# A change to a kernel

A Trainium2 kernel in Tile for eight cores. Each change is traced through the code before it is run; then its result is given, and at the end why.

## The inputs

From the reference program:

~~~python
kernel_name = 'mk_metaformer_d1_conv_nchw256_r2_8085ef'
_drawn_inputs = setup_float32
def setup_float32(seed: int=0):
    np.random.seed(seed)
    _w = jnp.asarray
    def _rec_inputs():
        import jax
        import jax.numpy as jnp
        _gk = jax.random.key(0)
        x = -0.0005153 + 1.001 * jax.random.normal(jax.random.fold_in(_gk, 1), (4, 128, 56, 56), jnp.float32)
        return x
    x = _rec_inputs()
    def _L0_conv_setup():
        import jax, jax.numpy as jnp
        import numpy as np
        B, C, G, K, S, P, R = (4, 128, 16, 7, 1, 3, 4)
        H = W = 56
        key = jax.random.key(0)
        k1, k2, k3 = jax.random.split(key, 3)
        x = jax.random.normal(k1, (B, C, H, W), jnp.float32)
        reduce_w = jax.random.normal(k2, (C // R, C), jnp.float32) * 0.05
        reduce_b = jnp.zeros((C // R,), jnp.float32)
        span_w = jax.random.normal(k3, (K * K * G, C // R), jnp.float32) * 0.05
        span_b = jnp.zeros((K * K * G,), jnp.float32)
        return {'x': x, 'reduce_w': reduce_w, 'reduce_b': reduce_b, 'span_w': span_w, 'span_b': span_b}
    _L0_conv_all = _L0_conv_setup()
    _L0_conv_in = {k: v for k, v in _L0_conv_all.items() if k in ('reduce_w', 'reduce_b', 'span_w', 'span_b')}
    del _L0_conv_all
    def _L0_ffn_setup():
        import jax, jax.numpy as jnp
        import numpy as np
        N_EXPERTS = 8
        TOP_K = 2
        key = jax.random.key(0)
        ks = jax.random.split(key, 5)
        B, T, C, E, H = (8, 1024, 128, 8, 341)
        scale = 1.0 / np.sqrt(C)
        return {'x': jax.random.normal(ks[0], (B, T, C), dtype=jnp.float32), 'router_w': jax.random.normal(ks[1], (E, C), dtype=jnp.float32) * scale, 'w1': jax.random.normal(ks[2], (E, H, C), dtype=jnp.float32) * scale, 'w2': jax.random.normal(ks[3], (E, C, H), dtype=jnp.float32) * (1.0 / np.sqrt(H)), 'w3': jax.random.normal(ks[4], (E, H, C), dtype=jnp.float32) * scale}
    _L0_ffn_all = _L0_ffn_setup()
    _L0_ffn_in = {k: v for k, v in _L0_ffn_all.items() if k in ('router_w', 'w1', 'w2', 'w3')}
    del _L0_ffn_all
    return {'x': x, 'L0_conv_reduce_w': _L0_conv_in['reduce_w'], 'L0_conv_reduce_b': _L0_conv_in['reduce_b'], 'L0_conv_span_w': _L0_conv_in['span_w'], 'L0_conv_span_b': _L0_conv_in['span_b'], 'L0_ffn_router_w': _L0_ffn_in['router_w'], 'L0_ffn_w1': _L0_ffn_in['w1'], 'L0_ffn_w2': _L0_ffn_in['w2'], 'L0_ffn_w3': _L0_ffn_in['w3']}
def setup_float32(seed=0):
    import zlib
    import numpy as np
    out = dict(_drawn_inputs(seed))
    spreads = {'L0_conv_reduce_b': (0.0, 0.1), 'L0_conv_span_b': (0.0, 0.1)}
    factors = {}
    for name, (base, spread) in spreads.items():
        noise = np.random.default_rng([zlib.crc32(name.encode()), seed]).standard_normal(out[name].shape)
        drawn = base * np.exp(spread * noise) if base else spread * noise
        out[name] = jnp.asarray(drawn.astype(out[name].dtype))
    for name, factor in factors.items():
        out[name] = (out[name] * factor).astype(out[name].dtype)
    return out
def setup_inputs():
    return {k: jnp.asarray(v).astype(jnp.bfloat16) for k, v in setup_float32(0).items()}
~~~

## The kernel

This version passes the check below.

~~~python
from contextlib import ExitStack
import concourse.bass as bass
from concourse import mybir
from concourse.kernels.custom_comms.operand import get_peer_info
from concourse.libnrt import ArmIdentity
DT = mybir.dt
AF = mybir.ActivationFunctionType
ALU = mybir.AluOpType
AX = mybir.AxisListType
BF, F32, F16 = DT.bfloat16, DT.float32, DT.float16
C, W, NE, HH = 128, 56, 8, 341
HC = 114
TOK = 784
CAP = 288
NS = NE * CAP
GC = 768
YP = 786
GA = 5
NA, NB = GA * CAP, (NE - GA) * CAP
MAGIC = 12582912.0
NT, TP = 7, 112
def input_shard_spec():
    return {"x": (("core_a", "core_b"), None, None, None)}
def kernel(tc, ins, outs):
    nc = tc.nc
    x = ins["x"]
    rw, rb = ins["L0_conv_reduce_w"], ins["L0_conv_reduce_b"]
    sw, sbias = ins["L0_conv_span_w"], ins["L0_conv_span_b"]
    wr, w1, w2, w3 = (ins["L0_ffn_" + n] for n in ("router_w", "w1", "w2", "w3"))
    out = outs[0]
    load = {"A": 0.0, "D": 0.0}
    EN = mybir.EngineType
    def evac(o, i, cols, eng=None):
        ca, cd = cols / 1.2 + 60, cols / 0.96 + 70
        if eng is None:
            eng = "A" if load["A"] + ca <= load["D"] + cd else "D"
        load[eng] += ca if eng == "A" else cd
        if eng == "A":
            nc.scalar.activation(o, i, AF.Copy)
        else:
            nc.vector.tensor_copy(o, i)
    def merge(a, b, na=1, nb=1):
        live = [a, b]
        while live[0] is not None or live[1] is not None:
            for i, n in ((0, na), (1, nb)):
                for _ in range(n):
                    if live[i] is not None and next(live[i], "end") == "end":
                        live[i] = None
    def limit(g, n):
        for _ in range(n):
            yield next(g)
    def chain(*gens):
        for g in gens:
            yield from g
    def merge_gen(a, b):
        live = [a, b]
        while live:
            for g in list(live):
                if next(g, "end") == "end":
                    live.remove(g)
            yield
    def run(g):
        for _ in g:
            pass
    with ExitStack() as es:
        cst = es.enter_context(tc.tile_pool(name="cst", bufs=1))
        wk = es.enter_context(tc.tile_pool(name="wk", bufs=2))
        psp = es.enter_context(tc.tile_pool(name="psp", bufs=8, space=bass.MemoryType.PSUM))
        def pst(shape, dtype=F32, name="ps"):
            return psp.tile(shape, dtype, name=name, tag="ps")
        order = lambda: tc.manual_schedule(engines={EN.PE, EN.Activation, EN.DVE, EN.Pool, EN.SP})
        xb = cst.tile([128, 34, W], BF, name="xb")
        idn = cst.tile([128, 128], BF, name="idn")
        eps6 = cst.tile([128, 1], F32, name="eps6")
        cen = cst.tile([128, 128], BF, name="cen")
        onesm = cst.tile([128, 128], BF, name="onesm")
        rwn = cst.tile([32, 128], BF, name="rwn")
        spn = cst.tile([98, 8, 97], BF, name="spn")
        sbn = cst.tile([8, 98], BF, name="sbn")
        hrow = cst.tile([1, 33], BF, name="hrow")
        rwT = cst.tile([128, 97], BF, name="rwT")
        wrn = cst.tile([8, 128], BF, name="wrn")
        w1n = cst.tile([HC, NE, 3, 128], BF, name="w1n", tag="s0")
        w3n = cst.tile([HC, NE, 3, 128], BF, name="w3n", tag="s1")
        w2n = cst.tile([128, NE, HH], BF, name="w2n", tag="s2")
        xn = cst.tile([128, 34, W], BF, name="xn")
        xw = cst.tile([128, 6, 34, 16], BF, name="xw", tag="s4")
        spd = cst.tile([97, 8, 160], BF, name="spd")
        def startup():
            nc.scalar.preload_act_table_set("natural_log_exp_and_others")
            pid = nc.sync.partition_id()
            hb = pid & 1
            nc.vector.memset(xb[:, 0:3, :], 0.0)
            nc.vector.memset(xb[:, 31:34, :], 0.0)
            nc.sync.dma_start(out=xb[:, bass.ds(3 - hb * 3, 31), :], in_=x[0, :, bass.ds(hb * 25, 31), :])
            nc.gpsimd.memset(idn[:], 0.0)
            nc.gpsimd.affine_select(out=idn[:], in_=idn[:], pattern=[[-1, 128]], compare_op=ALU.not_equal, fill=1.0, base=0, channel_multiplier=1)
            nc.vector.memset(eps6[:], 1e-6)
            nc.vector.tensor_scalar(cen[:], idn[:], -1.0 / 128, None, op0=ALU.add)
            nc.vector.memset(onesm[:], 1.0 / 128)
            swv = sw[:, :].rearrange("(k p) r -> p k r", p=98)
            nc.scalar.dma_start(out=spn[:, :, 0:32], in_=swv)
            nc.scalar.dma_start(out=spn[:, :, 64:96], in_=swv)
            nc.scalar.dma_start(out=rwn[:], in_=rw[:, :])
            nc.scalar.dma_start(out=sbn[:], in_=sbias[:].rearrange("(k n) -> k n", k=8))
            nc.scalar.dma_start(out=hrow[:, 0:32], in_=rb[:].rearrange("(o n) -> o n", o=1))
            nc.scalar.dma_start(out=wrn[:], in_=wr[:, :])
            nc.vector.memset(spn[:, :, 32:64], 0.0)
            nc.vector.memset(hrow[:, 32:33], 1.0)
            nc.vector.memset(rwT[:], 0.0)
            for k in range(3):
                n = min(HC, HH - k * HC)
                nc.sync.dma_start(out=w1n[0:n, :, k, :], in_=w1[:, k * HC:k * HC + n, :].rearrange("e h c -> h e c"))
                nc.sync.dma_start(out=w3n[0:n, :, k, :], in_=w3[:, k * HC:k * HC + n, :].rearrange("e h c -> h e c"))
            nc.sync.dma_start(out=w2n[:], in_=w2[:, :, :].rearrange("e c h -> c e h"))
            nc.vector.memset(xw[:, 0, :, 0:3], 0.0)
            nc.vector.memset(xw[:, 5, :, 9:16], 0.0)
            nc.vector.memset(spd[:], 0.0)
        mhalf = cst.tile([TP, NT], F32, name="mhalf")
        nc.vector.memset(mhalf[:], -0.5)
        e4 = cst.tile([128, 4, 128], BF, name="e4")
        ce4 = cst.tile([128, 4, 128], BF, name="ce4")
        rs = cst.tile([128, 4], F32, name="rs")
        wrT = cst.tile([128, 8], BF, name="wrT")
        hbias = cst.tile([97, 1], F32, name="hbias")
        def table():
            nc.scalar.preload_act_table_set("silu_and_others")
            load["A"] += 1300
            yield
        def masks():
            pt = pst([128, 8], BF)
            nc.tensor.transpose(pt[:], wrn[:], idn[0:8, 0:8])
            nc.vector.tensor_copy(wrT[:], pt[:])
            nc.vector.memset(e4[:], 0.0)
            yield
            for g in range(4):
                v = lambda t: t.rearrange("p (j g e) -> p g j e", g=4, e=8)[:, g]
                nc.vector.tensor_copy(v(e4[:, g, :]), v(idn[:]))
            yield
            nc.vector.tensor_reduce(rs[:], e4[:], axis=AX.X, op=ALU.add)
            nc.vector.tensor_scalar(rs[:], rs[:], 1.0 / 128, None, op0=ALU.mult)
            yield
            for g in range(4):
                nc.vector.tensor_scalar(ce4[:, g, :], e4[:, g, :], rs[:, g:g + 1], None, op0=ALU.subtract)
            yield
            load["D"] += 2500
        K = {}
        def band(shape, dtype, pattern, fills, name, fill0=0.0):
            t = cst.tile(shape, dtype, name=name)
            nc.gpsimd.memset(t[:], fill0)
            for base, cm, op, fill in fills:
                nc.gpsimd.affine_select(out=t[:], in_=t[:], pattern=pattern, compare_op=op, fill=fill, base=base, channel_multiplier=cm)
            K[name] = t
        def routing_consts():
            for t in every:
                nc.gpsimd.memset(t[:], 0.0)
                yield
            band([TP, TP], BF, [[1, TP]], [(0, -1, ALU.is_gt, 0.0)], "ltri", 1.0)
            K["ones1"] = cst.tile([TP, TP], BF, name="ones1")
            nc.gpsimd.memset(K["ones1"][:], 1.0)
            yield
            K["eoff"] = cst.tile([1, NT, NE], BF, name="eoff")
            for e in range(NE):
                nc.gpsimd.memset(K["eoff"][:, :, e:e + 1], float(e * CAP - 1024))
            K["tie"] = cst.tile([TP, NE], F32, name="tie")
            for e in range(NE):
                nc.gpsimd.memset(K["tie"][:, e:e + 1], 1.0 + e * 2.0 ** -20)
            yield
            io = cst.tile([TP, 144, 2 * NT], DT.int32, name="io", tag="s3")
            nc.gpsimd.iota(io[:], pattern=[[1, 144], [0, 2 * NT]], base=0, channel_multiplier=0)
            yield
            K["ia"] = cst.tile([TP, 144, 2 * NT], F16, name="ia")
            nc.gpsimd.tensor_copy(K["ia"][:], io[:])
            yield
            K["ib"] = cst.tile([TP, 16, 2 * NT], F16, name="ib")
            nc.gpsimd.tensor_scalar(K["ib"][:], K["ia"][:, 0:16, :], -1024.0, None, op0=ALU.add)
            tki = cst.tile([TP, 2, NT], DT.int32, name="tki")
            nc.gpsimd.iota(tki[:], pattern=[[0, 2], [TP, NT]], base=0, channel_multiplier=1)
            K["tk"] = cst.tile([TP, 2 * NT], F16, name="tk")
            nc.gpsimd.tensor_copy(K["tk"][:], tki[:].rearrange("p a b -> p (a b)"))
            yield
            band([16, 8, 16], F16, [[0, 8], [-1, 16]], [(0, 1, ALU.not_equal, 1.0)], "rep")
            yield
            band([TP, 8, 16], F16, [[0, 8], [-1, 16]], [(-16 * k, 1, ALU.not_equal, 1.0) for k in range(7)], "b16")
            yield
            band([TP, NT], F32, [[-16, NT]], [(0, 1, ALU.is_ge, 0.0)], "m7", 1.0)
            nc.gpsimd.affine_select(out=K["m7"][:], in_=K["m7"][:], pattern=[[16, NT]], compare_op=ALU.is_ge, fill=0.0, base=15, channel_multiplier=-1)
            yield
        def conv_weights():
            yield
            pt = pst([128, 32], BF)
            nc.tensor.transpose(pt[:], rwn[:], idn[0:32, 0:32])
            for c in (0, 64):
                nc.vector.tensor_copy(rwT[:, c:c + 32], pt[:])
            nc.vector.memset(hbias[:], 0.0)
            ph = pst([97, 1])
            for c in (0, 64):
                nc.tensor.matmul(ph[c:c + 33], lhsT=hrow[:], rhs=idn[0:1, 0:1], start=True, stop=True)
                nc.vector.tensor_copy(hbias[c:c + 33], ph[c:c + 33])
            yield
            pt = pst([98, 8], BF)
            nc.tensor.transpose(pt[:], sbn[:], idn[0:8, 0:8])
            for c in (32, 96):
                nc.vector.tensor_copy(spn[:, :, c], pt[:])
            yield
            pt = pst([97, 8, 98], BF)
            for k in range(8):
                nc.tensor.transpose(pt[:, k, :], spn[:, k, :], idn[0:98, 0:98])
            for b, o in ((0, 0), (64, 49)):
                dst = lambda p0, p1: spd[p0:p1, :, 32:144].rearrange("p k (y q) -> p k y q", q=16)[:, :, :, 0:7]
                for kk in range(8):
                    nc.vector.tensor_copy(dst(b, b + 33)[:, kk], pt[b:b + 33, kk, o:o + 49].rearrange("p (y q) -> p y q", q=7))
                    if kk % 4 == 3:
                        yield
        def ln(r0, r1):
            n = (r1 - r0) * W
            xc = pst([128, 7 * W])
            nc.tensor.matmul(xc[:, 0:n], lhsT=cen[:], rhs=xb[:, r0:r1, :].rearrange("p a b -> p (a b)"), start=True, stop=True)
            sq = wk.tile([128, 7 * W], BF, name="sq")
            nc.scalar.activation(sq[:, 0:n], xc[:, 0:n], AF.Square)
            yield
            va = pst([128, 7 * W])
            nc.tensor.matmul(va[:, 0:n], lhsT=onesm[:], rhs=sq[:, 0:n], start=True, stop=True)
            lg = wk.tile([128, 7 * W], F32, name="ln")
            nc.scalar.activation(lg[:, 0:n], va[:, 0:n], AF.Ln, bias=eps6[:, 0:1])
            nc.scalar.activation(lg[:, 0:n], lg[:, 0:n], AF.Exp, scale=-0.5)
            yield
            xnf = xn[:, r0:r1, :].rearrange("p a b -> p (a b)")
            nc.vector.tensor_tensor(xnf, in0=xc[:, 0:n], in1=lg[:, 0:n], op=ALU.mult)
            nc.gpsimd.tensor_copy(xw[:, 0, r0:r1, 3:16], xn[:, r0:r1, 0:13])
            for tx in range(1, 5):
                (nc.vector if tx < 3 else nc.gpsimd).tensor_copy(xw[:, tx, r0:r1, :], xn[:, r0:r1, 10 * tx - 3:10 * tx + 13])
            nc.gpsimd.tensor_copy(xw[:, 5, r0:r1, 0:9], xn[:, r0:r1, 47:56])
            load["A"] += 1500
            load["D"] += 1000
            yield
        w1T = cst.tile([128, NE, 3, HC], BF, name="w1T")
        w3T = cst.tile([128, NE, 3, HC], BF, name="w3T")
        w2T = cst.tile([HC, NE, 3, 128], BF, name="w2T")
        def weight_prep():
            for e in range(NE):
                for wn, wT in ((w1n, w1T), (w3n, w3T)):
                    pt = pst([128, 3, HC], BF)
                    for k in range(3):
                        n = min(HC, HH - k * HC)
                        nc.tensor.transpose(pt[:, k, 0:n], wn[0:n, e, k, :], idn[0:n, 0:n])
                    evac(wT[:, e].rearrange("p a b -> p (a b)")[:, 0:HH], pt[:].rearrange("p a b -> p (a b)")[:, 0:HH], HH)
                    yield
                pt = pst([HC, 3, 128], BF)
                for k in range(3):
                    n = min(HC, HH - k * HC)
                    nc.tensor.transpose(pt[0:n, k, :], w2n[:, e, k * HC:k * HC + n], idn[:])
                evac(w2T[0:HC, e, 0:2, :], pt[0:HC, 0:2, :], 256)
                evac(w2T[0:HC - 1, e, 2, :], pt[0:HC - 1, 2, :], 128)
                yield
        def conv(hf, res):
            r0 = 14 * hf
            h = wk.tile([97, 14, 60], BF, name="h")
            nc.gpsimd.memset(h[:, :, 56:60], 0.0)
            for k in range(2):
                ph = pst([97, 7 * W])
                nc.tensor.matmul(ph[:], lhsT=rwT[:], rhs=xn[:, r0 + 3 + 7 * k:r0 + 10 + 7 * k, :].rearrange("p a b -> p (a b)"), start=True, stop=True)
                nc.scalar.activation(h[:, 7 * k:7 * k + 7, 0:W], ph[:].rearrange("p (a b) -> p a b", b=W), AF.Identity, bias=hbias[:, 0:1])
                load["A"] += 400
                yield
            xt = wk.tile([128, 42, 128], BF, name="xt", bufs=1)
            B4 = [wk.tile([128, 4, 20, 42], BF, name="B", bufs=4) for _ in range(4)]
            def windows(i):
                t0, t1 = 8 * i, min(42, 8 * i + 8)
                pt = pst([128, 8, 128], BF)
                for t in range(t0, t1):
                    tx, ty = t // 7, t % 7
                    nc.tensor.transpose(pt[:, t - t0, :], xw[:, tx, r0 + 2 * ty:r0 + 2 * ty + 8, :].rearrange("p a b -> p (a b)"), idn[:])
                evac(xt[:, t0:t1, :], pt[:, 0:t1 - t0, :], (t1 - t0) * 128)
            for gp in range(8):
                for dy in range(2):
                    pb = [pst([128, 10, 42]) for _ in range(2)]
                    for dx in range(10):
                        for o in range(2):
                            p = 64 * o
                            st = 16 + (1 - dy) * 16 - dx
                            rhs = h[p:p + 33, dy:14:2, dx:60:10].rearrange("p y t -> p t y")
                            nc.tensor.matmul(pb[o][:, dx, :], lhsT=spd[p:p + 33, gp, st:st + 128], rhs=rhs, start=True, stop=True)
                    for o in range(2):
                        evac(B4[gp // 2][:, 2 * (gp % 2) + o, 10 * dy:10 * dy + 10, :], pb[o][:], 420)
                    yield
                if 1 <= gp < 7:
                    windows(gp - 1)
                    yield
            ur = wk.tile([128, 7, 8, W], BF, name="ur", bufs=1)
            for ty in range(7):
                pu = pst([128, 8, 60])
                for tx in range(6):
                    t = tx * 7 + ty
                    nd = 10 if tx < 5 else 6
                    for j in range(4):
                        rhs = B4[j][:, :, :, t].rearrange("p g (y d) -> p (g y) d", y=2)[:, :, 0:nd]
                        nc.tensor.matmul(pu[32 * j:32 * j + 32, :, 10 * tx:10 * tx + nd], lhsT=xt[:, t, 32 * j:32 * j + 32], rhs=rhs, start=True, stop=True, tile_position=(0, 32 * j))
                evac(ur[:, ty], pu[:, :, 0:W], 448)
                yield
            for msk, ident in ((ce4, cen), (e4, idn)):
                parts = []
                for y0, y1 in ((0, 4), (4, 7)):
                    n = (y1 - y0) * 112
                    p = pst([128, 448])
                    for g in range(4):
                        nc.tensor.matmul(p[:, 0:n], lhsT=msk[:, g, :], rhs=ur[:, y0:y1, 2 * g:2 * g + 2, :].rearrange("p a b w -> p a (b w)"), start=(g == 0), stop=False)
                    nc.tensor.matmul(p[:, 0:n], lhsT=ident[:], rhs=xb[:, r0 + 3 + 2 * y0:r0 + 3 + 2 * y1, :].rearrange("p a b -> p (a b)"), start=False, stop=True)
                    parts.append((y0 * 112, n, p))
                    yield
                res.append(parts)
        def small(n=130):
            load["D"] += n
        def front(hf, res, F):
            TC, T = res
            ones1 = K["ones1"]
            bc = lambda t: t.unsqueeze(2).to_broadcast([TP, NT, NE])
            flat = lambda t: t.rearrange("p a b -> p (a b)")
            flat2 = lambda t: t.rearrange("p j a b -> p j (a b)")
            two = lambda t: flat(t).unsqueeze(1).to_broadcast([TP, 2, NT * NE])
            t_bf = F["t_bf"] = wk.tile([128, TOK], BF, name="t_bf")
            sq = wk.tile([128, TOK], BF, name="sq2")
            hi = wk.tile([128, TOK], BF, name="hi")
            lo = wk.tile([128, TOK], BF, name="lo")
            for (o, n, p) in TC:
                nc.scalar.activation(sq[:, o:o + n], p[:, 0:n], AF.Square)
                nc.vector.tensor_copy(hi[:, o:o + n], p[:, 0:n])
                load["A"] += n / 1.2 + 60
                yield
                nc.vector.tensor_tensor(lo[:, o:o + n], in0=p[:, 0:n], in1=hi[:, o:o + n], op=ALU.subtract)
                load["D"] += 2 * n / 0.96 + 130
            pv = pst([TP, NT])
            for k in range(NT):
                s = slice(k * TP, k * TP + TP)
                nc.tensor.matmul(pv[:, k:k + 1], lhsT=sq[:, s], rhs=onesm[:, 0:1], start=True, stop=True)
            ve = wk.tile([TP, NT], F32, name="ve")
            nc.vector.tensor_scalar(ve[:], pv[:], 1e-5, None, op0=ALU.add)
            rstd = wk.tile([TP, NT], F32, name="rstd")
            nc.gpsimd.tensor_tensor(rstd[:], in0=ve[:], in1=mhalf[:], op=ALU.pow)
            rstb = wk.tile([TP, NT], BF, name="rstb")
            nc.gpsimd.tensor_copy(rstb[:], rstd[:])
            yield
            pl = pst([TP, NT, NE])
            for k in range(NT):
                s = slice(k * TP, k * TP + TP)
                nc.tensor.matmul(pl[:, k, :], lhsT=hi[:, s], rhs=wrT[:], start=True, stop=False)
                nc.tensor.matmul(pl[:, k, :], lhsT=lo[:, s], rhs=wrT[:], start=False, stop=True)
            for (o, n, p) in T:
                evac(t_bf[:, o:o + n], p[:, 0:n], n, "A")
            yield
            m1 = wk.tile([TP, NT], F32, name="m1")
            nc.vector.tensor_reduce(m1[:], pl[:], axis=AX.X, op=ALU.max)
            small()
            yield
            d = wk.tile([TP, NT, NE], F32, name="d")
            nc.vector.tensor_tensor(d[:], in0=pl[:], in1=bc(m1[:]), op=ALU.subtract)
            small()
            yield
            yield
            nc.vector.tensor_tensor(d[:], in0=d[:], in1=bc(rstd[:]), op=ALU.mult)
            small()
            yield
            dp = wk.tile([TP, NT, NE], F32, name="dp")
            nc.vector.scalar_tensor_tensor(dp[:], in0=d[:], scalar=1.0, in1=K["tie"][:].unsqueeze(1).to_broadcast([TP, NT, NE]), op0=ALU.subtract, op1=ALU.mult)
            th = wk.tile([TP, NT, NE], F32, name="th")
            nc.scalar.activation(th[:], d[:], AF.Tanh, scale=0.5)
            small()
            yield
            nc.vector.tensor_reduce(m1[:], dp[:], axis=AX.X, op=ALU.max)
            pb = [pst([128, 4, TP]) for _ in range(2)]
            for k in range(NT):
                nc.tensor.matmul(pb[k // 4][:, k % 4, :], lhsT=rstb[:, k:k + 1].to_broadcast([TP, 128]), rhs=idn[0:TP, 0:TP], start=True, stop=True)
            small()
            yield
            k12 = wk.tile([TP, 2, NT, NE], F32, name="k12")
            nc.vector.tensor_tensor(k12[:, 0], in0=dp[:], in1=bc(m1[:]), op=ALU.is_equal)
            den = wk.tile([TP, NT, NE], F32, name="den")
            nc.vector.tensor_scalar(den[:], th[:], -1.0, 1.0, op0=ALU.mult, op1=ALU.add)
            small(230)
            yield
            d2 = wk.tile([TP, NT, NE], F32, name="d2")
            nc.vector.scalar_tensor_tensor(d2[:], in0=k12[:, 0], scalar=-1e30, in1=dp[:], op0=ALU.mult, op1=ALU.add)
            nc.vector.reciprocal(den[:], den[:])
            small(550)
            yield
            m2 = wk.tile([TP, NT], F32, name="m2")
            nc.vector.tensor_reduce(m2[:], d2[:], axis=AX.X, op=ALU.max)
            ex = wk.tile([TP, NT, NE], F32, name="ex")
            nc.vector.scalar_tensor_tensor(ex[:], in0=th[:], scalar=1.0, in1=den[:], op0=ALU.add, op1=ALU.mult)
            small(260)
            yield
            sel = wk.tile([TP, NT, NE], BF, name="sel")
            nc.vector.tensor_tensor(sel[:], in0=dp[:], in1=bc(m2[:]), op=ALU.is_ge)
            tn = F["tn"] = wk.tile([128, TOK], BF, name="tn")
            nc.vector.tensor_tensor(tn[:, 0:448], in0=hi[:, 0:448], in1=flat(pb[0][:]), op=ALU.mult)
            small(660)
            yield
            pp = pst([TP, NT, NE])
            ppf, self_ = flat(pp[:]), flat(sel[:])
            nc.tensor.matmul(ppf, lhsT=K["ltri"][:], rhs=self_, start=True, stop=False)
            nc.tensor.matmul(ppf, lhsT=ones1[0:1, :], rhs=flat(K["eoff"][:]), start=False, stop=False)
            for k in range(1, NT):
                nc.tensor.matmul(ppf[:, k * NE:], lhsT=ones1[:], rhs=self_[:, 0:(NT - k) * NE], start=False, stop=(k == NT - 1))
            pc = pst([TP, NE])
            for k in range(NT):
                nc.tensor.matmul(pc[:], lhsT=ones1[:], rhs=sel[:, k, :], start=(k == 0), stop=(k == NT - 1))
            nc.vector.tensor_tensor(k12[:, 1], in0=sel[:], in1=k12[:, 0], op=ALU.subtract)
            nc.vector.tensor_tensor(tn[:, 448:784], in0=hi[:, 448:784], in1=flat(pb[1][:, 0:3, :]), op=ALU.mult)
            small(550)
            yield
            sp_ = wk.tile([TP, 2, NT, NE], F32, name="sp_")
            nc.vector.tensor_tensor(flat2(sp_[:]), in0=ppf.unsqueeze(1).to_broadcast([TP, 2, NT * NE]), in1=flat2(k12[:]), op=ALU.mult)
            z = wk.tile([TP, NT], F32, name="z")
            nc.vector.tensor_reduce(z[:], ex[:], axis=AX.X, op=ALU.add)
            small(310)
            yield
            s12 = wk.tile([TP, 2 * NT], F32, name="s12")
            nc.vector.tensor_reduce(s12[:], sp_[:].rearrange("p j a b -> p (j a) b"), axis=AX.X, op=ALU.add)
            ge = wk.tile([TP, 2, NT, NE], F32, name="ge")
            nc.vector.tensor_tensor(flat2(ge[:]), in0=two(ex[:]), in1=flat2(k12[:]), op=ALU.mult)
            small(370)
            yield
            sa = wk.tile([TP, 2 * NT], F32, name="sa")
            nc.vector.tensor_scalar(sa[:], s12[:], -7.5, 1.0 / 16, op0=ALU.add, op1=ALU.mult)
            g12 = wk.tile([TP, 2, NT], F32, name="g12")
            nc.vector.tensor_reduce(g12[:], ge[:], axis=AX.X, op=ALU.add)
            small(260)
            yield
            nc.vector.tensor_scalar(sa[:], sa[:], MAGIC, None, op0=ALU.add)
            gs = wk.tile([TP, NT], F32, name="gs")
            nc.vector.tensor_tensor(gs[:], in0=g12[:, 0], in1=g12[:, 1], op=ALU.add)
            small(160)
            yield
            sa16 = wk.tile([TP, 2 * NT], F16, name="sa16")
            nc.vector.tensor_scalar(sa16[:], sa[:], MAGIC - 64.0, None, op0=ALU.subtract)
            nc.vector.scalar_tensor_tensor(gs[:], in0=z[:], scalar=1e-9, in1=gs[:], op0=ALU.mult, op1=ALU.add)
            small(160)
            yield
            sb16 = wk.tile([TP, 2 * NT], F16, name="sb16")
            nc.vector.scalar_tensor_tensor(sb16[:], in0=sa16[:], scalar=-16.0, in1=s12[:], op0=ALU.mult, op1=ALU.add)
            oa = wk.tile([TP, 144, 2 * NT], F16, name="oa", bufs=1)
            nc.vector.tensor_tensor(oa[:], in0=K["ia"][:], in1=sa16[:].unsqueeze(1).to_broadcast([TP, 144, 2 * NT]), op=ALU.is_equal)
            small(1200)
            yield
            ob = wk.tile([TP, 16, 2 * NT], F16, name="ob")
            nc.vector.tensor_tensor(ob[:], in0=K["ib"][:], in1=sb16[:].unsqueeze(1).to_broadcast([TP, 16, 2 * NT]), op=ALU.is_equal)
            nc.vector.tensor_reduce(F["mxc"][:, hf:hf + 1], pc[:], axis=AX.X, op=ALU.max)
            nc.vector.tensor_tensor(ob[:], in0=ob[:], in1=K["tk"][:].unsqueeze(1).to_broadcast([TP, 16, 2 * NT]), op=ALU.mult)
            small(470)
            yield
            r12 = wk.tile([TP, 2 * NT, NT], F16, name="r12")
            nc.vector.scalar_tensor_tensor(r12[:], in0=s12[:].unsqueeze(2).to_broadcast([TP, 2 * NT, NT]), scalar=float(NS - 1 - 1024), in1=K["m7"][:].unsqueeze(1).to_broadcast([TP, 2 * NT, NT]), op0=ALU.min, op1=ALU.mult)
            nc.vector.reciprocal(gs[:], gs[:])
            small(280)
            yield
            pi = pst([16, 144])
            for j in range(2 * NT):
                nc.tensor.matmul(pi[:], lhsT=ob[:, :, j], rhs=oa[:, :, j], start=(j == 0), stop=(j == 2 * NT - 1))
            ok = wk.tile([TP, 2], F32, name="ok")
            nc.vector.tensor_scalar(ok[:, 0:1], F["mxc"][:, hf:hf + 1], float(CAP), None, op0=ALU.is_le)
            nc.vector.tensor_scalar(ok[:, 1:2], F["mxc"][:, hf:hf + 1], float(CAP), None, op0=ALU.is_gt)
            small(160)
            yield
            ix16 = wk.tile([16, 144], F16, name="ix16")
            nc.vector.tensor_copy(ix16[:], pi[:])
            small(220)
            yield
            pr = pst([128, 144])
            nc.tensor.matmul(pr[:], lhsT=flat(K["rep"][:]), rhs=ix16[:], start=True, stop=True)
            pq = pst([128, 2, 49])
            nc.tensor.matmul(flat(pq[:]), lhsT=flat(K["b16"][:]), rhs=flat(r12[:]), start=True, stop=True)
            gix = F["gix"] = wk.tile([128, 144], DT.uint16, name="gix")
            nc.vector.tensor_copy(gix[:], pr[:])
            xg = F["xg"] = cst.tile([128, NS], BF, name=f"xg{hf}", tag=f"s{hf}")
            for k in range(3):
                nc.gpsimd.indirect_copy(xg[:, k * GC:(k + 1) * GC], tn[:], gix[:, k * 48:k * 48 + 48], i_know_this_is_slow=True)
            small(220)
            yield
            yix = F["yix"] = wk.tile([128, 2, 2, 50], DT.uint16, name="yix")
            nc.gpsimd.memset(yix[:], 0)
            nc.vector.tensor_scalar(yix[:, 0, :, 0:49], pq[:], 1024.0, float(NA), op0=ALU.add, op1=ALU.min)
            nc.vector.tensor_scalar(yix[:, 1, :, 0:49], pq[:], 1024.0 - NA + 1, 0.0, op0=ALU.add, op1=ALU.max)
            gb = F["gb"] = wk.tile([TP, 2, NT], BF, name="gb")
            nc.vector.scalar_tensor_tensor(gb[:], in0=g12[:], scalar=ok[:, 0:1], in1=gs[:].unsqueeze(1).to_broadcast([TP, 2, NT]), op0=ALU.mult, op1=ALU.mult)
            small(400)
            ge1 = wk.tile([TP, NT, NE], F32, name="ge1")
            nc.gpsimd.tensor_tensor(ge1[:], in0=ge[:, 0], in1=ge[:, 1], op=ALU.add)
            nc.gpsimd.tensor_tensor(ge1[:], in0=ge1[:], in1=bc(gs[:]), op=ALU.mult)
            gt = F["gt"] = wk.tile([TP, NT, NE], BF, name="gt")
            nc.gpsimd.tensor_scalar(gt[:], ge1[:], ok[:, 1:2], None, op0=ALU.mult)
        def ffn(hf, F):
            xg, gb = F["xg"], F["gb"]
            ya_, yb_ = F["ya"] = cst.tile([128, NA + 1], BF, name=f"ya{hf}"), cst.tile([128, NB + 1], BF, name=f"yb{hf}")
            nc.vector.memset(ya_[:, NA:NA + 1], 0.0)
            nc.vector.memset(yb_[:, 0:1], 0.0)
            F["yg"] = {}
            F["gbc"] = gbc = cst.tile([128, 2, TOK], BF, name=f"gbc{hf}", tag=("s2", "s3")[hf])
            todo = []
            pys = {}
            def second(e, k, hh):
                m = min(HC, HH - k * HC)
                if k == 0:
                    pys[e] = pst([128, CAP])
                nc.tensor.matmul(pys[e][:], lhsT=w2T[0:m, e, k, :], rhs=hh[0:m], start=(k == 0), stop=(k == 2))
                if k == 2:
                    dst = ya_[:, e * CAP:e * CAP + CAP] if e < GA else yb_[:, 1 + (e - GA) * CAP:1 + (e - GA) * CAP + CAP]
                    evac(dst, pys.pop(e)[:], CAP)
                    if e in (GA - 1, NE - 1):
                        gather(e // GA if e < NE - 1 else 1)
            def gather(g):
                for j in range(2):
                    yg = cst.tile([128, YP], BF, name=f"yg{g}{j}")
                    nc.gpsimd.indirect_copy(yg[:], (ya_, yb_)[g][:], F["yix"][:, g, j, :], i_know_this_is_slow=True)
                    F["yg"][g, j] = yg
            for e in range(NE):
                se = slice(e * CAP, e * CAP + CAP)
                for k in range(3):
                    m = min(HC, HH - k * HC)
                    p1 = pst([HC, CAP])
                    p3 = pst([HC, CAP])
                    nc.tensor.matmul(p1[0:m], lhsT=w1T[:, e, k, 0:m], rhs=xg[:, se], start=True, stop=True)
                    nc.tensor.matmul(p3[0:m], lhsT=w3T[:, e, k, 0:m], rhs=xg[:, se], start=True, stop=True)
                    sl = wk.tile([HC, CAP], BF, name="sl", bufs=3)
                    nc.scalar.activation(sl[0:m], p1[0:m], AF.Silu)
                    load["A"] += 300
                    hh = wk.tile([HC, CAP], BF, name="hh", bufs=5)
                    nc.vector.tensor_tensor(hh[0:m], in0=sl[0:m], in1=p3[0:m], op=ALU.mult)
                    load["D"] += 370
                    todo.append((e, k, hh))
                    if len(todo) > 3:
                        second(*todo.pop(0))
                    if e in (1, 2) and k < 2:
                        j, (k0, k1_) = e - 1, ((0, 4), (4, 7))[k]
                        p = pst([128, 4, TP])
                        for kk in range(k0, k1_):
                            nc.tensor.matmul(p[:, kk - k0, :], lhsT=gb[:, j, kk:kk + 1].to_broadcast([TP, 128]), rhs=idn[0:TP, 0:TP], start=True, stop=True)
                        n = (k1_ - k0) * TP
                        evac(gbc[:, j, k0 * TP:k1_ * TP], p[:, 0:k1_ - k0, :].rearrange("p a b -> p (a b)"), n)
                    yield
            while todo:
                second(*todo.pop(0))
                yield
        def combine(hf, F, o_sb, lag):
            po = [pst([128, 392]) for _ in range(2)]
            for i in range(2):
                nc.tensor.matmul(po[i][:], lhsT=idn[:], rhs=F["t_bf"][:, 392 * i:392 * i + 392], start=True, stop=False)
            for g, j in ((0, 0), (0, 1), (1, 0), (1, 1)):
                yg = F["yg"][g, j]
                ym = wk.tile([128, TOK], BF, name="ym")
                nc.vector.tensor_tensor(ym[:], in0=yg[:, 0:TOK], in1=F["gbc"][:, j, :], op=ALU.mult)
                load["D"] += 480
                for _ in range(lag):
                    yield
                for i in range(2):
                    nc.tensor.matmul(po[i][:], lhsT=idn[:], rhs=ym[:, 392 * i:392 * i + 392], start=False, stop=(g == 1 and j == 1))
            nc.scalar.activation(o_sb[:, 0:392], po[0][:], AF.Copy)
            nc.vector.tensor_copy(o_sb[:, 392:784], po[1][:])
        def ffn_dense():
            acc = cst.tile([128, 2, TOK], F32, name="acc", tag="s4")
            nc.vector.memset(acc[:], 0.0)
            with tc.For_i(0, NE, 1) as e:
                we = bass.ds(e, 1)
                for hf in range(2):
                    tn, gt = F[hf]["tn"], F[hf]["gt"]
                    for k0, k1_ in ((0, 4), (4, 7)):
                        n = (k1_ - k0) * TP
                        s = slice(k0 * TP, k1_ * TP)
                        pg = pst([128, 4, TP])
                        for k in range(k0, k1_):
                            nc.tensor.matmul(pg[:, k - k0, :], lhsT=gt[:, k, we].to_broadcast([TP, 128]), rhs=idn[0:TP, 0:TP], start=True, stop=True)
                        tg = cst.tile([128, 448], BF, name="tg")
                        nc.vector.tensor_tensor(tg[:, 0:n], in0=tn[:, s], in1=pg[:].rearrange("p a b -> p (a b)")[:, 0:n], op=ALU.mult)
                        py = pst([128, 448])
                        for k in range(3):
                            m = min(HC, HH - k * HC)
                            p1 = pst([HC, 448])
                            p3 = pst([HC, 448])
                            nc.tensor.matmul(p1[0:m, 0:n], lhsT=w1T[:, we, k, 0:m], rhs=tn[:, s], start=True, stop=True)
                            nc.tensor.matmul(p3[0:m, 0:n], lhsT=w3T[:, we, k, 0:m], rhs=tg[:, 0:n], start=True, stop=True)
                            sl = cst.tile([HC, 448], BF, name="dsl")
                            nc.scalar.activation(sl[0:m, 0:n], p1[0:m, 0:n], AF.Silu)
                            hh = cst.tile([HC, 448], BF, name="dhh")
                            nc.vector.tensor_tensor(hh[0:m, 0:n], in0=sl[0:m, 0:n], in1=p3[0:m, 0:n], op=ALU.mult)
                            nc.tensor.matmul(py[:, 0:n], lhsT=w2T[0:m, we, k, :], rhs=hh[0:m, 0:n], start=(k == 0), stop=(k == 2))
                        nc.vector.tensor_tensor(acc[:, hf, s], in0=acc[:, hf, s], in1=py[:, 0:n], op=ALU.add)
            for hf in range(2):
                t_bf = F[hf]["t_bf"]
                nc.vector.tensor_tensor(t_bf[:], in0=t_bf[:], in1=acc[:, hf], op=ALU.add)
        every = [cst.tile([128, 8, TOK], BF, name=f"every{i}") for i in range(2)]
        PA = {(a.node_id_4, a.logical): a.pa for a in (ArmIdentity(k, n=512) for k in range(512))}
        mine = [cst.tile([128, TOK], BF, name=f"mine{i}") for i in range(2)]
        mxc = cst.tile([TP, 2], DT.int32, name="mxc")
        F = [{"mxc": mxc}, {"mxc": mxc}]
        R = [[], []]
        def send(cc, hf):
            for arm in tc.SwitchCoreId([EN.Pool], n=512):
                rank = arm.logical % 8
                root = PA[arm.node_id_4, arm.logical - rank]
                if rank:
                    to = get_peer_info(arm.pa, root)
                    cc.remote_dma(every[hf][:, rank, :], mine[hf][:], remote_sem=cc.sems[4 * hf + rank // 2], pid=to.peer_pid, routing_id=to.peer_routing_id, dma_engine_mask=to.peer_dma_mask)
                else:
                    if hf == 0:
                        cc.wait_entry_barrier(synchronizes=[every[hf][:]])
                    for b in range(4):
                        inc = sum(bin(get_peer_info(PA[arm.node_id_4, arm.logical + r], root).peer_dma_mask).count("1") for r in range(max(1, 2 * b), 2 * b + 2))
                        cc.wait_inc(cc.sems[4 * hf + b], inc, acquire=[every[hf][:, max(1, 2 * b):2 * b + 2, :]])
            o_hf = lambda b, r: out[b].rearrange("c (h y) w -> c h (y w)", h=2)[:, r, hf * TOK:hf * TOK + TOK]
            nc.sync.dma_start(out=o_hf(0, 0), in_=mine[hf][:])
            nc.sync.dma_start(out=o_hf(0, 1), in_=every[hf][:, 1, :])
            for b in range(1, 4):
                eng = nc.scalar if b == 2 and hf == 1 else nc.sync
                eng.dma_start(
                    out=out[b].rearrange("c (h y) w -> c h (y w)", h=2)[:, :, hf * TOK:hf * TOK + TOK],
                    in_=every[hf][:, 2 * b:2 * b + 2, :],
                )
        with order():
            startup()
            merge(merge_gen(merge_gen(ln(0, 7), ln(7, 14)), ln(14, 20)), conv_weights())
            merge(conv(0, R[0]), chain(ln(20, 27), ln(27, 34), table(), masks(), merge_gen(weight_prep(), routing_consts())), 1, 1)
            late = lambda f, *a: (yield from f(*a))
            g0 = chain(late(front, 0, R[0], F[0]), late(ffn, 0, F[0]))
            for _ in merge_gen(conv(1, R[1]), limit(g0, 36)):
                pass
            merge(late(front, 1, R[1], F[1]), g0, 1, 1)
            mxa = cst.tile([TP, 1], DT.int32, name="mxa")
            nc.vector.tensor_reduce(mxa[:], mxc[:], axis=AX.X, op=ALU.max)
        rv = nc.values_load(mxa[0:1, 0:1], min_val=0, max_val=2 * TOK)
        with tc.If(rv > CAP, preferred_fallthrough_block=False):
            ffn_dense()
        g1 = ffn(1, F[1])
        with tc.collective(replica_groups=[list(range(8))], shared_outs=[t[:] for t in every], sems=8) as cc:
            with order():
                for _ in range(4):
                    next(g1)
                for _ in combine(0, F[0], mine[0], 2):
                    next(g1)
            send(cc, 0)
            with order():
                run(g1)
                run(combine(1, F[1], mine[1], 0))
            send(cc, 1)
~~~

## The check

Each version is built for the chip and then run in the instruction-level simulator with its race detector on. The run must end, and the outputs must be finite and agree with the reference within bounds. A version can fail by a data race, a semaphore race, a deadlock, NaN or inf, wrong values, a read of memory that it has not written, or a refusal by the build. The simulator fills memory that was never written with NaN and refuses most reads of bytes that still belong to an earlier tile. Tile gives a tile its slot at its first write; tiles of one tag take their slots in the order in which the code first writes them, while other ready work may be reordered; a deadlock over slots is found when the kernel is built.

## Change 1, to the kernel above

~~~diff
--- before.py
+++ after.py
@@ -172,14 +172,14 @@
             K["ia"] = cst.tile([TP, 144, 2 * NT], F16, name="ia")
             nc.gpsimd.tensor_copy(K["ia"][:], io[:])
             yield
-            K["ib"] = cst.tile([TP, 16, 2 * NT], F16, name="ib")
-            nc.gpsimd.tensor_scalar(K["ib"][:], K["ia"][:, 0:16, :], -1024.0, None, op0=ALU.add)
+            K["ib"] = cst.tile([TP, 32, 2 * NT], F16, name="ib")
+            nc.gpsimd.tensor_scalar(K["ib"][:], K["ia"][:, 0:32, :], -1024.0, None, op0=ALU.add)
             tki = cst.tile([TP, 2, NT], DT.int32, name="tki")
             nc.gpsimd.iota(tki[:], pattern=[[0, 2], [TP, NT]], base=0, channel_multiplier=1)
             K["tk"] = cst.tile([TP, 2 * NT], F16, name="tk")
             nc.gpsimd.tensor_copy(K["tk"][:], tki[:].rearrange("p a b -> p (a b)"))
             yield
-            band([16, 8, 16], F16, [[0, 8], [-1, 16]], [(0, 1, ALU.not_equal, 1.0)], "rep")
+            band([128, 8, 16], F16, [[0, 8], [-1, 16]], [(-32 * k, 1, ALU.not_equal, 1.0) for k in range(4)], "rep")
             yield
             band([TP, 8, 16], F16, [[0, 8], [-1, 16]], [(-16 * k, 1, ALU.not_equal, 1.0) for k in range(7)], "b16")
             yield
@@ -253,9 +253,10 @@
                 evac(w2T[0:HC, e, 0:2, :], pt[0:HC, 0:2, :], 256)
                 evac(w2T[0:HC - 1, e, 2, :], pt[0:HC - 1, 2, :], 128)
                 yield
-        def conv(hf, res):
+        hs = {}
+        def reduce_h(hf):
             r0 = 14 * hf
-            h = wk.tile([97, 14, 60], BF, name="h")
+            h = hs[hf] = wk.tile([97, 14, 60], BF, name="h")
             nc.gpsimd.memset(h[:, :, 56:60], 0.0)
             for k in range(2):
                 ph = pst([97, 7 * W])
@@ -263,6 +264,9 @@
                 nc.scalar.activation(h[:, 7 * k:7 * k + 7, 0:W], ph[:].rearrange("p (a b) -> p a b", b=W), AF.Identity, bias=hbias[:, 0:1])
                 load["A"] += 400
                 yield
+        def conv(hf, res):
+            r0 = 14 * hf
+            h = hs[hf]
             xt = wk.tile([128, 42, 128], BF, name="xt", bufs=1)
             B4 = [wk.tile([128, 4, 20, 42], BF, name="B", bufs=4) for _ in range(4)]
             def windows(i):
@@ -318,6 +322,8 @@
             flat = lambda t: t.rearrange("p a b -> p (a b)")
             flat2 = lambda t: t.rearrange("p j a b -> p j (a b)")
             two = lambda t: flat(t).unsqueeze(1).to_broadcast([TP, 2, NT * NE])
+            yix = F["yix"] = wk.tile([128, 2, 2, 50], DT.uint16, name="yix")
+            nc.gpsimd.memset(yix[:], 0)
             t_bf = F["t_bf"] = wk.tile([128, TOK], BF, name="t_bf")
             sq = wk.tile([128, TOK], BF, name="sq2")
             hi = wk.tile([128, TOK], BF, name="hi")
@@ -442,10 +448,10 @@
             nc.vector.tensor_tensor(oa[:], in0=K["ia"][:], in1=sa16[:].unsqueeze(1).to_broadcast([TP, 144, 2 * NT]), op=ALU.is_equal)
             small(1200)
             yield
-            ob = wk.tile([TP, 16, 2 * NT], F16, name="ob")
-            nc.vector.tensor_tensor(ob[:], in0=K["ib"][:], in1=sb16[:].unsqueeze(1).to_broadcast([TP, 16, 2 * NT]), op=ALU.is_equal)
+            ob = wk.tile([TP, 32, 2 * NT], F16, name="ob")
+            nc.vector.tensor_tensor(ob[:], in0=K["ib"][:], in1=sb16[:].unsqueeze(1).to_broadcast([TP, 32, 2 * NT]), op=ALU.is_equal)
             nc.vector.tensor_reduce(F["mxc"][:, hf:hf + 1], pc[:], axis=AX.X, op=ALU.max)
-            nc.vector.tensor_tensor(ob[:], in0=ob[:], in1=K["tk"][:].unsqueeze(1).to_broadcast([TP, 16, 2 * NT]), op=ALU.mult)
+            nc.vector.tensor_tensor(ob[:], in0=ob[:], in1=K["tk"][:].unsqueeze(1).to_broadcast([TP, 32, 2 * NT]), op=ALU.mult)
             small(470)
             yield
             r12 = wk.tile([TP, 2 * NT, NT], F16, name="r12")
@@ -453,15 +459,16 @@
             nc.vector.reciprocal(gs[:], gs[:])
             small(280)
             yield
-            pi = pst([16, 144])
+            pi = pst([128, 144])
             for j in range(2 * NT):
-                nc.tensor.matmul(pi[:], lhsT=ob[:, :, j], rhs=oa[:, :, j], start=(j == 0), stop=(j == 2 * NT - 1))
+                c = j % 4
+                nc.tensor.matmul(pi[32 * c:32 * c + 32, :], lhsT=ob[:, :, j], rhs=oa[:, :, j], start=(j < 4), stop=(j >= 2 * NT - 4), tile_position=(0, 32 * c))
             ok = wk.tile([TP, 2], F32, name="ok")
             nc.vector.tensor_scalar(ok[:, 0:1], F["mxc"][:, hf:hf + 1], float(CAP), None, op0=ALU.is_le)
             nc.vector.tensor_scalar(ok[:, 1:2], F["mxc"][:, hf:hf + 1], float(CAP), None, op0=ALU.is_gt)
             small(160)
             yield
-            ix16 = wk.tile([16, 144], F16, name="ix16")
+            ix16 = wk.tile([128, 144], F16, name="ix16")
             nc.vector.tensor_copy(ix16[:], pi[:])
             small(220)
             yield
@@ -476,8 +483,7 @@
                 nc.gpsimd.indirect_copy(xg[:, k * GC:(k + 1) * GC], tn[:], gix[:, k * 48:k * 48 + 48], i_know_this_is_slow=True)
             small(220)
             yield
-            yix = F["yix"] = wk.tile([128, 2, 2, 50], DT.uint16, name="yix")
-            nc.gpsimd.memset(yix[:], 0)
+            yix = F["yix"]
             nc.vector.tensor_scalar(yix[:, 0, :, 0:49], pq[:], 1024.0, float(NA), op0=ALU.add, op1=ALU.min)
             nc.vector.tensor_scalar(yix[:, 1, :, 0:49], pq[:], 1024.0 - NA + 1, 0.0, op0=ALU.add, op1=ALU.max)
             gb = F["gb"] = wk.tile([TP, 2, NT], BF, name="gb")
@@ -617,22 +623,29 @@
         with order():
             startup()
             merge(merge_gen(merge_gen(ln(0, 7), ln(7, 14)), ln(14, 20)), conv_weights())
-            merge(conv(0, R[0]), chain(ln(20, 27), ln(27, 34), table(), masks(), merge_gen(weight_prep(), routing_consts())), 1, 1)
+            run(reduce_h(0))
+            merge(conv(0, R[0]), chain(ln(20, 27), ln(27, 34), reduce_h(1), table(), masks(), merge_gen(weight_prep(), routing_consts())), 1, 1)
             late = lambda f, *a: (yield from f(*a))
-            g0 = chain(late(front, 0, R[0], F[0]), late(ffn, 0, F[0]))
-            for _ in merge_gen(conv(1, R[1]), limit(g0, 36)):
-                pass
-            merge(late(front, 1, R[1], F[1]), g0, 1, 1)
+            def stretched(g):
+                for _ in g:
+                    yield
+                    yield
+            def nothing(n):
+                for _ in range(n):
+                    yield
+            f0 = late(ffn, 0, F[0])
+            merge(conv(1, R[1]), chain(late(front, 0, R[0], F[0]), nothing(6), stretched(limit(f0, 5))))
+            merge(late(front, 1, R[1], F[1]), f0, 2, 1)
             mxa = cst.tile([TP, 1], DT.int32, name="mxa")
             nc.vector.tensor_reduce(mxa[:], mxc[:], axis=AX.X, op=ALU.max)
+            g1 = ffn(1, F[1])
+            for _ in range(4):
+                next(g1)
         rv = nc.values_load(mxa[0:1, 0:1], min_val=0, max_val=2 * TOK)
         with tc.If(rv > CAP, preferred_fallthrough_block=False):
             ffn_dense()
-        g1 = ffn(1, F[1])
         with tc.collective(replica_groups=[list(range(8))], shared_outs=[t[:] for t in every], sems=8) as cc:
             with order():
-                for _ in range(4):
-                    next(g1)
                 for _ in combine(0, F[0], mine[0], 2):
                     next(g1)
             send(cc, 0)
~~~

### Trace

1. Hunks in diff order.
 - `K["ib"]` goes from [TP,16,14] to [TP,32,14] F16, reading `K["ia"][:, 0:32, :]`. `rep` goes from 16 to 128 partitions with four fills.
 - `conv` is split: `reduce_h(hf)` writes `hs[hf]` (wk tag `h`, two slots, `ph` in PSUM), and `conv` reads it.
 - `yix` and its memset move to the head of `front`.
 - `ob` goes to 32 columns.
 - `pi` goes to [128,144], with `tile_position=(0, 32 * c)` and new start/stop flags. `ix16` goes to 128 partitions.
 - The later `yix` line only looks the tile up.
 - The driver runs `reduce_h` early, runs `front(0)` beside `conv(1)`, then five steps of `f0`, then `front(1)` with `f0` at 2:1. The first four steps of `g1` come before `values_load` and the If.

2. `ib` and `ob`. `ia` has 144 rows, so 0:32 is inside it. Values -1024..-993 are exact in F16. With v = s12 + 1024, `sa16` is floor(v/16) and `sb16` is v mod 16 - 1024, which lies in -1024..-1009. Can columns 16..31 match? They hold -1008..-993, so they compare false and become 0 after the multiply by `tk`. They are written, finite and zero.

3. `pi` flags. c = j % 4 over j = 0..13. Quadrant 0 gets j = 0,4,8,12; quadrant 1 gets 1,5,9,13; quadrant 2 gets 2,6,10; quadrant 3 gets 3,7,11. `start=(j < 4)` marks 0,1,2,3, the first of each. `stop=(j >= 10)` marks 10,11,12,13, the last of each. Does the start at j=1 destroy the sum begun at j=0? The Trainium skill's PSUM page says a first matmul clears the bits of its bank only on the 32-partition quadrants it writes, and that groups in different quadrants of a bank are independent. Each group here owns a whole quadrant, M being 32, so nothing is lost.

4. Legality of those matmuls. lhsT is `ob[:, :, j]`, 112 rows by 32 columns from partition 0. The output starts at 0, 32, 64 or 96, equal to the column position. All four use row position 0, so they differ only in column tile, which the PSUM page permits to share a bank. 144 F32 take 576 bytes, one bank. The F16 operand step is 28 bytes, element-aligned. Nothing refused.

5. `ix16` and `rep`. `tensor_copy(ix16[:], pi[:])` reads 128 partitions: every quadrant has 32 written columns of output, so all 128 are written. `rep` fills 1 where p - 32k - i = 0, i in 0..15, so rows 32k+i map to i and rows 32k+16.. stay 0. The sum over p adds four partials. A slot holds at most one token number up to 783, exact in F16, and the other partials are 0. `pr` is the same list as before. The contraction is 128 by 128, legal.

6. `yix`. The memset now comes at the start of `front`; two slots, two calls. Writers of columns 0:49 follow through `F["yix"]`, and column 49 keeps the memset's 0. `gather` reads the same tile. Bytes are written before the first read.

7. `reduce_h`. `run(reduce_h(0))` reads xn rows 3..16, written by ln(0,20), and `rwT`, `hbias` from `conv_weights`, which the preceding merge ran to its end. `reduce_h(1)` reads rows 17..30 after ln(27,34) in the same chain. Is `hs[1]` present when `conv(1)` starts? The first merge ends only after its chain is exhausted, so yes. Both `h` tiles are live at once, in two slots. Identity runs before `table()`, as `reduce_h(0)` also does under the first set.

8. `masks` before use. `conv` now yields 2*8 + 6 = 22, then 7, then 4. The `ce4` matmul is issued in its 30th step. In the chain, ln takes 6 steps, `reduce_h(1)` 2, `table` 1, `masks` 5: about 14. The write precedes the read. `xt` and `ur` with one slot, and `B` with four, are first written by `conv(1)` after all of `conv(0)`'s reads are issued.

9. The driver's generators. `front(0)` yields 26 times; call 27 finishes it and enters `nothing(6)`, covering calls 27..32; call 33 starts `f0`. So `F[0]["xg"]` exists before `ffn` looks it up. `limit` calls `next(g)` five times and does not close `f0`; the later merge resumes it. `R[1]` is full when `front(1)` first runs.

10. PSUM slots, eight. Can the in-order program fill them with tiles whose reader comes later? Early in `conv(1)`: four parts of `R[0]` plus two `pb` is six. Calls 2 and 3 release the TC pair, then `pv` and `pl` come. At the `pp` call, `pb[1]`, `pp`, `pc` plus two of conv is five. At the end of `conv(1)`: four parts, then `p1`, `p3`, six. In the five `f0` steps, four parts, one `pys`, and the `gbc` tile; `p1` and `p3` already have their readers issued. Six there, and seven when the fifth step takes `p1` and `p3`. In the 2:1 merge the parts fall to two and then zero while `pys` holds one, because `todo` is first-in first-out. Below eight throughout.

11. `sl`, `hh`. `f0` is exhausted before `g1` begins. Four `g1` steps make four `hh` (five slots); step 4 calls `second(0, 0, hh)`, so `pys[0]` stays open and three `hh` stay live across the If. Can `ffn_dense` disturb them? Its tiles have other names in `cst`, its PSUM peak of `py`, `p1`, `p3` is three of the seven free slots, and a start in another bank cannot clear `pys[0]`'s bits. It rewrites only `t_bf` and its own tiles; the four steps read `xg`, weights and `gb`. Neither order changes values.

12. Tags taken earlier. `gbc1` (tag s3) is first written in `g1` step 4; its predecessor `io` was last read by the copy into `ia`. `xg1` follows `w3n` after `weight_prep`. `acc` follows `xw`, read last in `conv(1)`. No earlier tile is still needed.

13. `g1` later: 4 steps, then eight through `combine(0)` (four yg times lag 2), then `run(g1)`. 27 yields exist, so no `StopIteration`. In `combine(0)`, two `po`, `pys`, `p1`, `p3`, `p` make six.

14. Space. In bytes with 32-byte rounding, `cst` was about 124064 and `wk` about 90240, together 214304. That exceeds the 208 KiB (212992) that the Trainium skill's SBUF page gives as about usable, yet this code builds, so the real limit is higher or the rounding differs. Growth is 448 for `ib` and 896 for two `ob`: 1344, to 215648. 224 KiB is 229376. The printed lines do not give the exact limit; it remains a small risk.

15. Weighing. No step reaches a fault. The riskiest new access is the four-quadrant accumulation in `pi`, closed by `start=(j < 4)` with `pi[32 * c:32 * c + 32, :]`; next is `pys[0]` held open across the If, closed by bank separation. Residual risk lies in space and in the builder's handling of live tiles around the If. The forecast is a pass.

Verdict before the run: it passes the check (chance of passing: 81 in 100).

### Result

The version deadlocked.

~~~text
concourse.bass_interp.DeadlockException: Deadlock detected!
Tile ps_2495 (needed by I-2480, BassTileConditionalBlock from kernel.py::645) is waiting for a slot of tag 'ps' (without tag= or offset=, a tile's tag is its name) of pool 'psp' (bufs=8); only 1 of that tag's slots is held (by ps_2457), but this control-flow block can't start until as many are free as its body uses.
If the tiles on a line above must be live at the same time, raise bufs= for their tag or give some of them another tag.
Core 0, ins I-2646, InstMatmult from kernel.py::552 deadlocked waiting for instruction I-2637, InstTensorTensor from kernel.py::594 to complete in instruction I-2646
Core 0, ins I-2646, InstMatmult from kernel.py::552 deadlocked waiting for instruction I-2630, InstMatmult from kernel.py::585 to start in instruction I-2646
Core 0, ins I-2647, InstMatmult from kernel.py::552 deadlocked waiting for instruction I-2637, InstTensorTensor from kernel.py::594 to complete in instruction I-2647
Core 0, ins I-2647, InstMatmult from kernel.py::552 deadlocked waiting for instruction I-2646, InstMatmult from kernel.py::552 to start in instruction I-2647
Core 0, ins I-2652, InstMatmult from kernel.py::527 deadlocked waiting for instruction I-2647, InstMatmult from kernel.py::552 to start in instruction I-2652
Core 0, ins I-2653, InstMatmult from kernel.py::528 deadlocked waiting for instruction I-2652, InstMatmult from kernel.py::527 to start in instruction I-2653
Core 0, ins I-2655, InstActivation from kernel.py::530 deadlocked waiting for instruction I-2652, InstMatmult from kernel.py::527 to complete in instruction I-2655
Core 0, ins I-2655, InstActivation from kernel.py::530 deadlocked waiting for instruction I-2647, InstMatmult from kernel.py::552 to start in instruction I-2655
Core 0, ins I-2657, InstTensorTensor from kernel.py::533 deadlocked waiting for instruction I-2655, InstActivation from kernel.py::530 to complete in instruction I-2657
[cut]
~~~

## Trying a fix

The `tc.If` at line 645 waits for a slot of tag 'ps'. Only `ps_2457` is held, so seven free slots of eight are too few: the body of `ffn_dense` needs all eight. The change put four steps of `g1` before the If. Each of the first three appends to `todo`, and their `p1` and `p3` are read in the step. The fourth makes `len(todo)` four and calls `second(0, 0, hh)`, which opens `pys[0]`, likely `ps_2457`. Its `evac` comes only with k == 2, in a step whose matmuls `order()` keeps behind line 552, and line 552 waits for line 594 inside the If, so the If and that step wait for each other. The message shows line 552 waiting for line 594 and line 527 waiting for line 552; it is cut after line 533. One repair is to leave no PSUM tile open at the If. PSUM has only eight banks, so the fourth step goes behind it. This is the only such step printed.

~~~diff
--- before.py
+++ after.py
@@ -640,5 +640,5 @@
             nc.vector.tensor_reduce(mxa[:], mxc[:], axis=AX.X, op=ALU.max)
             g1 = ffn(1, F[1])
-            for _ in range(4):
+            for _ in range(3):
                 next(g1)
         rv = nc.values_load(mxa[0:1, 0:1], min_val=0, max_val=2 * TOK)
@@ -647,4 +647,5 @@
         with tc.collective(replica_groups=[list(range(8))], shared_outs=[t[:] for t in every], sems=8) as cc:
             with order():
+                next(g1)
                 for _ in combine(0, F[0], mine[0], 2):
                     next(g1)
~~~

After three steps `todo` holds three `hh` tiles, which lie in SBUF under a tag that `ffn_dense` does not use, and no `pys` exists. All eight PSUM slots can come free before the If. The fourth step then runs where the original ran it, and `combine(0)` still takes eight more of the 27 yields. No bytes are added. What remains is a fault this one hid, perhaps in the quadrant accumulation of `pi` or in the PSUM order of the new merges. A pass is likely. Chance of passing: 86 in 100.

The patched version passed the check.

The patch cures the fault for the check: three steps of `g1` leave no PSUM tile open at the If. It gives up only the fourth early step, which returns behind the If. Using fewer PSUM tiles inside `ffn_dense` could be another place to mend. The pass covers the other hunks only together and proves none alone, and the patched version was not run on a chip.

## Why change 1 failed

The rule comes from the message: the block "can't start until as many are free as its body uses". The body of `For_i` in `ffn_dense` calls `pst` 4 × (`pg`, `py`, three `p1`, three `p3`) = 32 times for tag `ps`. The message does not print the demand, but a refusal with seven slots free implies all eight. Before the change, `g1 = ffn(1, F[1])` stood after the If, and `front` and `ffn` had emptied every earlier `ps` tile.

On a chip. The build stops while the instructions are being ordered, so no program exists and nothing reaches a chip.

The trace in hindsight. Step 11 failed. It saw that "`pys[0]` stays open" across the If, then closed the suspicion with "its PSUM peak of `py`, `p1`, `p3` is three of the seven free slots". That counts tiles live at once. It assumed, without checking, that a control-flow block takes slots one by one as ordinary code does. The block's whole demand had to be compared with the seven free slots.

Step 10's "Below eight throughout" counted only the ordered regions and left the If out. Step 15 closed the risk "by bank separation", which answers whether accumulation bits survive, not whether a slot is free. Its residual risk "in the builder's handling of live tiles around the If" was the right suspicion, but it was not followed up.

Step 8 counts five steps for `masks`, whose code has four yields, so its sum is 13 rather than 14. Its conclusion holds, since `ce4` is still written well before the 30th step of `conv`.

Step 14's space worry is settled for the build: the patched version keeps the same SBUF tiles and passed. Its sum was also wrong. The `yg` tiles are named `yg{g}{j}` without `hf`, so both halves share four slots of 1600 bytes. By the same rounding `cst` comes to 117664, not 124064, and the total before the change to 207904, or 209248 after it. Both are below 212992, so there was no excess to explain.

To carry over. When a change leaves a pool tile open across a Tile If whose body does not use that tile, add the slots so held to the slots that the block's body uses for that tag, and see that the sum is at most `bufs`. The body's use can be well above its peak of live tiles: here, tiles allocated afresh inside the body's loops claimed the whole tag.
